# Retiming of the ScalarE side jobs (PSUM evacuation, projection copies, source-row copy) within the chunk loop of the fast path

A Trainium2 kernel in raw Bass, reviewed for correctness before it was run.

## The reference

~~~python
import numpy as np
import jax
import jax.numpy as jnp
def _softmax(x, axis=-1):
    return jax.nn.softmax(x, axis=axis)
def _gelu(x):
    return jax.nn.gelu(x, approximate=True)
def _silu(x):
    return jax.nn.silu(x)
def _sigmoid(x):
    return jax.nn.sigmoid(x)
def _layernorm(x, axis=-1, eps=1e-05):
    m = jnp.mean(x, axis=axis, keepdims=True)
    v = jnp.var(x, axis=axis, keepdims=True)
    return (x - m) / jnp.sqrt(v + eps)
def _scatter_add(tgt, idx, src, axis=0):
    return tgt.at[idx].add(src)
def _segment_sum(src, seg, n):
    return jax.ops.segment_sum(src, seg, n)
kernel_name = 'mk_adj_resnorm_d4_adj_r2_af7c5c'
def setup_inputs(seed: int=0):
    np.random.seed(seed)
    _w = jnp.asarray
    def _rec_inputs():
        import jax
        import jax.numpy as jnp
        _gk = jax.random.key(seed)
        x = -0.006082 + 1.001 * jax.random.normal(jax.random.fold_in(_gk, 1), (4096, 64), jnp.float32)
        _w = (1.0 + jnp.arange(4096, dtype=jnp.float32)) ** (-0.5)
        _w = _w / _w.mean()
        _pij = jnp.clip(0.000976562 * _w[:, None] * _w[None, :], 0.0, 1.0)
        _a = jax.random.uniform(jax.random.fold_in(_gk, 2), (4096, 4096)) < _pij
        adj = _a.astype(jnp.int32)
        return (x, adj)
    x, adj = _rec_inputs()
    def _L0_gnn_setup():
        import jax, jax.numpy as jnp
        import numpy as np
        ALPHA = 0.2
        NEG_INF = -9000000000000000.0
        key = jax.random.key(seed)
        k1, k2, k3, k4 = jax.random.split(key, 4)
        N, F_IN, F_OUT = (512, 64, 64)
        h = jax.random.normal(k1, (N, F_IN), dtype=jnp.float32)
        adj = jax.random.randint(k2, (N, N), 0, 2, dtype=jnp.int32)
        lim_W = 1.414 * np.sqrt(6.0 / (F_IN + F_OUT))
        W = jax.random.uniform(k3, (F_IN, F_OUT), minval=-lim_W, maxval=lim_W, dtype=jnp.float32)
        lim_a = 1.414 * np.sqrt(6.0 / (2 * F_OUT + 1))
        a = jax.random.uniform(k4, (2 * F_OUT, 1), minval=-lim_a, maxval=lim_a, dtype=jnp.float32)
        return {'h': h, 'adj': adj, 'W': W, 'a': a}
    _L0_gnn_all = _L0_gnn_setup()
    _L0_gnn_in = {k: v for k, v in _L0_gnn_all.items() if k in ('W', 'a')}
    del _L0_gnn_all
    def _L1_gnn_setup():
        import jax, jax.numpy as jnp
        import numpy as np
        N = 4096
        F_IN = 64
        F_OUT = 64
        NEG_SLOPE = 0.01
        MASK_FILL = -1000000000000.0
        key = jax.random.key(seed)
        k1, k2, k3, k4 = jax.random.split(key, 4)
        x = jax.random.normal(k1, (N, F_IN), dtype=jnp.float32)
        adj_matrix = jax.random.randint(k2, (N, N), 0, 2, dtype=jnp.int32)
        W = jax.random.normal(k3, (F_IN, F_OUT), dtype=jnp.float32) * (1.0 / np.sqrt(F_IN))
        a = jax.random.normal(k4, (2 * F_IN, 1), dtype=jnp.float32) * (1.0 / np.sqrt(2 * F_IN))
        return {'x': x, 'adj_matrix': adj_matrix, 'W': W, 'a': a}
    _L1_gnn_all = _L1_gnn_setup()
    _L1_gnn_in = {k: v for k, v in _L1_gnn_all.items() if k in ('W', 'a')}
    del _L1_gnn_all
    def _L2_gnn_setup():
        import jax, jax.numpy as jnp
        import numpy as np
        N = 4096
        D = 64
        NEG_INF = -9000000000000000.0
        LEAKY_SLOPE = 0.01
        key = jax.random.key(seed)
        k1, k2, k3 = jax.random.split(key, 3)
        h = jax.random.normal(k1, (N, D), dtype=jnp.float32)
        adj = jax.random.randint(k2, (N, N), 0, 2, dtype=jnp.int32)
        bound = float(np.sqrt(6.0 / (2 * D + 1)))
        a = jax.random.uniform(k3, (2 * D, 1), dtype=jnp.float32, minval=-bound, maxval=bound)
        return {'h': h, 'adj': adj, 'a': a}
    _L2_gnn_all = _L2_gnn_setup()
    _L2_gnn_in = {k: v for k, v in _L2_gnn_all.items() if k in ('a',)}
    del _L2_gnn_all
    def _L3_gnn_setup():
        import jax, jax.numpy as jnp
        import numpy as np
        ALPHA = 0.2
        NEG_BIG = jnp.float32(-9000000000000000.0)
        key = jax.random.key(seed)
        k1, k2, k3, k4 = jax.random.split(key, 4)
        N, F_IN, F_OUT = (4096, 64, 64)
        inputs = jax.random.normal(k1, (N, F_IN), dtype=jnp.float32)
        adj = jax.random.randint(k2, (N, N), 0, 2, dtype=jnp.int32)
        gain = 1.414
        lim_w = gain * np.sqrt(6.0 / (F_IN + F_OUT))
        W = jax.random.uniform(k3, (F_IN, F_OUT), dtype=jnp.float32, minval=-lim_w, maxval=lim_w)
        lim_a = gain * np.sqrt(6.0 / (2 * F_OUT + 1))
        a = jax.random.uniform(k4, (2 * F_OUT, 1), dtype=jnp.float32, minval=-lim_a, maxval=lim_a)
        return {'inputs': inputs, 'adj': adj, 'W': W, 'a': a}
    _L3_gnn_all = _L3_gnn_setup()
    _L3_gnn_in = {k: v for k, v in _L3_gnn_all.items() if k in ('W', 'a')}
    del _L3_gnn_all
    return {'x': x, 'adj': adj, 'L0_gnn_W': _L0_gnn_in['W'], 'L0_gnn_a': _L0_gnn_in['a'], 'L1_gnn_W': _L1_gnn_in['W'], 'L1_gnn_a': _L1_gnn_in['a'], 'L2_gnn_a': _L2_gnn_in['a'], 'L3_gnn_W': _L3_gnn_in['W'], 'L3_gnn_a': _L3_gnn_in['a']}
def reference(x, adj, L0_gnn_W, L0_gnn_a, L1_gnn_W, L1_gnn_a, L2_gnn_a, L3_gnn_W, L3_gnn_a):
    import jax
    import jax.numpy as jnp
    def _L0_gnn_ref(h, adj, W, a):
        import jax, jax.numpy as jnp
        import numpy as np
        ALPHA = 0.2
        NEG_INF = -9000000000000000.0
        F_OUT = W.shape[1]
        Wh = h @ W
        a1, a2 = (a[:F_OUT, 0], a[F_OUT:, 0])
        e = (Wh @ a1)[:, None] + (Wh @ a2)[None, :]
        e = jax.nn.leaky_relu(e, negative_slope=ALPHA)
        scores = jnp.where(adj > 0, e, jnp.float32(NEG_INF))
        attention = jax.nn.softmax(scores, axis=1)
        h_prime = attention @ Wh
        return jax.nn.elu(h_prime)
    def _L1_gnn_ref(x, adj_matrix, W, a):
        import jax, jax.numpy as jnp
        import numpy as np
        N = 4096
        F_IN = 64
        F_OUT = 64
        NEG_SLOPE = 0.01
        MASK_FILL = -1000000000000.0
        h = x @ W
        a1 = a[:F_OUT, 0]
        a2 = a[F_OUT:, 0]
        f1 = h @ a1
        f2 = h @ a2
        e = jax.nn.leaky_relu(f1[:, None] + f2[None, :], NEG_SLOPE)
        e = jnp.where(adj_matrix > 0, e, MASK_FILL)
        attention = jax.nn.softmax(e, axis=1)
        h_prime = attention @ h
        return jax.nn.elu(h_prime)
    def _L2_gnn_ref(h, adj, a):
        import jax, jax.numpy as jnp
        import numpy as np
        N = 4096
        D = 64
        NEG_INF = -9000000000000000.0
        LEAKY_SLOPE = 0.01
        a1 = a[:D, 0]
        a2 = a[D:, 0]
        src = h @ a1
        dst = h @ a2
        e = src[:, None] + dst[None, :]
        e = jnp.where(e > 0, e, LEAKY_SLOPE * e)
        e = jnp.where(adj > 0, e, NEG_INF)
        attention = jax.nn.softmax(e, axis=1)
        h_prime = attention @ h
        return h_prime
    def _L3_gnn_ref(inputs, adj, W, a):
        import jax, jax.numpy as jnp
        import numpy as np
        ALPHA = 0.2
        NEG_BIG = jnp.float32(-9000000000000000.0)
        Wh = inputs @ W
        F_out = W.shape[1]
        a_src = a[:F_out, 0]
        a_dst = a[F_out:, 0]
        e = (Wh @ a_src)[:, None] + (Wh @ a_dst)[None, :]
        e = jnp.where(e > 0, e, ALPHA * e)
        scores = jnp.where(adj > 0, e, NEG_BIG)
        attention = jax.nn.softmax(scores, axis=1)
        h_prime = attention @ Wh
        return jax.nn.elu(h_prime)
    x = _layernorm(x + _L0_gnn_ref(x, adj, L0_gnn_W, L0_gnn_a), axis=-1)
    x = _layernorm(x + _L1_gnn_ref(x, adj, L1_gnn_W, L1_gnn_a), axis=-1)
    x = _layernorm(x + _L2_gnn_ref(x, adj, L2_gnn_a), axis=-1)
    x = _layernorm(x + _L3_gnn_ref(x, adj, L3_gnn_W, L3_gnn_a), axis=-1)
    return x
_drawn_inputs = setup_inputs
def setup_inputs(seed=0):
    import zlib
    import numpy as np
    out = dict(_drawn_inputs(seed))
    spreads = {}
    factors = {}
    for name, (base, spread) in spreads.items():
        noise = np.random.default_rng([zlib.crc32(name.encode()), seed]).standard_normal(out[name].shape)
        drawn = base * np.exp(spread * noise) if base else spread * noise
        out[name] = jnp.asarray(drawn.astype(out[name].dtype))
    for name, factor in factors.items():
        out[name] = (out[name] * factor).astype(out[name].dtype)
    return out
~~~

## The kernel before

This version passed the check below.

Parts that the change does not touch are left out, as marked.

~~~python
from contextlib import ExitStack
import concourse.bass as bass
from concourse import mybir
from concourse.alu_op_type import AluOpType as ALU
ACT = mybir.ActivationFunctionType
AX_X = mybir.AxisListType.X
F32 = mybir.dt.float32
F16 = mybir.dt.float16
FP8 = mybir.dt.float8e4
U8 = mybir.dt.uint8
U32 = mybir.dt.uint32
I32 = mybir.dt.int32
RMAX = bass.bass_isa.ReduceOp.max
P = 128
N = 4096
D = 64
L = 4
NB = N // P
G = 8
GB = NB // G
GN = N // G
SLOPES = (0.2, 0.01, 0.01, 0.2)
HAS_ELU = (1.0, 1.0, 0.0, 1.0)
EPS = 1e-5
EDGE = 2.0
EDGE_BYTE = 64.0
EDGE_WORD = 0x40404040
S_COL, D_COL, H_COL = 0, 1, 2
PW = H_COL + D
EPI = 12
CT = 2
NC = NB // CT
ERING = 4
TRING = 8
SRING = 3
AHEAD = 12
VT = 4
NV = NB // VT
EARLY = 24
XPARTS = 4
BANKS = 7
F = D + 1
UP = 128.0
LOW = 4096.0
MAX_RANGE = 18.0
MAX_ABOVE = 2.0
MAX_SQUARE = 4761.0
K = 2.0 ** 40
ACT_TILES_FIRST = (2, 2, 1, 2)
ACT_TILES = (1, 2, 1, 2)
SETUP_AT, COPY_AT = (1, 2, 3, 4, 6), (7, 9)
SPREAD_AT, SROW_AT = (9, 10, 11, 12), 13
EVACUATE_AT = 3
HSUM_AT, HCOPY_AT = 1, 3
RECIP_AT, EXP_AT, ELU_AT, VARIANCE_AT = 8, 11, 11, 13
VARIANCE_SOON = 12
DMAX_AT, V_AT = 8, 11
SPLIT_AT, LOWS_AT = (12, 13, 14, 15), (14, 15)
SHIFT_AT, LOW6_AT = 8, 12
LATE_AT = 13
class Bag:
    pass
def place(nc, ctx):
    m = Bag()
    def sb(name, shape, dt):
        return ctx.enter_context(nc.sbuf_tensor(name, shape, dt))
    m.mask = sb("mask", [P, G, NB, GN], FP8)
    m.x = sb("x", [P, NB, D], F32)
    m.stage = sb("stage", [P, SRING, CT, GN], I32)
    m.proj = sb("proj", [P, NB, PW + 1], F32)
    m.shared = sb("shared", [P, 2 * VT * F], F32)
    m.xT = m.shared[0:D, 0:GN]
    m.t2 = m.shared[:, 0:GB * D].rearrange("p (b n) -> p b n", b=GB)
    m.squared = m.t2
    m.vals = sb("vals", [P, NB * 4 * F], F16)
    m.srow = sb("srow", [P, 2, GN], F32)
    m.steps = sb("steps", [P, TRING, CT, GN], FP8)
    m.edges = sb("edges", [P, ERING, 2, CT, GN], FP8)
    m.nd = sb("nd", [P, GB, F], F32)
    m.sums = sb("sums", [P, 4, GB, F], F32)
    low = m.sums[:, 2:4, :, :].rearrange("p a b n -> p (a b n)")
    m.t0 = low[:, 0:GB * F].rearrange("p (b n) -> p b n", b=GB)
    m.t1 = low[:, GB * F:GB * (F + D)].rearrange("p (b n) -> p b n", b=GB)
    m.small = sb("small", [P, 8, GB], F32)
    m.halfneg = sb("halfneg", [P, GB], F32)
    m.ident = sb("ident", [P, P], F32)
    m.ones = sb("ones", [P, P], F32)
    m.wall = sb("wall", [D, L, PW], F32)
    m.par = sb("par", [P, L, 2], F32)
    m.wcur = sb("wcur", [D, PW], F32)
    m.pcur = sb("pcur", [P, 2], F32)
    m.hsum = sb("hsum", [P, F], F32)
    m.cols = sb("cols", [P, 9, NB], F32)
    m.stats = sb("stats", [P, 32], F32)
    m.bad = sb("bad", [P, 1], I32)
    m.ps = ctx.enter_context(nc.psum_tensor("ps", [P, 8, 512], F32))
    return m
def apart(eng, turn):
    if not isinstance(turn, int):
        eng.nop(nofuse=True)
def general(nc, m, x, out):
    with ExitStack() as ctx:
        def sem(name):
            return ctx.enter_context(nc.semaphore("g_" + name))
        x_loaded = sem("x_loaded")
        par_ready = sem("par_ready")
        xT_in_psum = sem("xT_in_psum")
        xT_ready = sem("xT_ready")
        proj_in_psum = sem("proj_in_psum")
        proj_ready = sem("proj_ready")
        hsum_in_psum = sem("hsum_in_psum")
        hsum_ready = sem("hsum_ready")
        dneg_ready = sem("dneg_ready")
        dmin_ready = sem("dmin_ready")
        dve_step = sem("dve_step")
        acc_step = sem("acc_step")
        accT_in_psum = sem("accT_in_psum")
        chain = sem("chain")
        rows_in_psum = sem("rows_in_psum")
        rows_ready = sem("rows_ready")
        low_ready = sem("low_ready")
        score_ready = sem("score_ready")
        exp_ready = sem("exp_ready")
        prob_ready = sem("prob_ready")
        prob_used = sem("prob_used")
        epi = epilogue_semaphores(sem)
        out_done = sem("out_done")
        f = m.vals[:].bitcast(F32)
        def region(k, n=1):
            return f[:, k * GN:(k + n) * GN]
        acc = region(0)
        rows = region(1, 2).rearrange("p (r i) -> p r i", r=2)
        score = region(3, 2).rearrange("p (r i) -> p r i", r=2)
        prob = region(5, 2).rearrange("p (r i) -> p r i", r=2)
        stage = m.stage[:].bitcast(F32).rearrange("p a t n -> p (a t) n")
        diag = stage[:, 0:2, :]
        cols = stage[:, 2, :]
        dshift = cols[:, 0:NB]
        dslope = cols[:, NB:2 * NB]
        dneg = cols[:, 2 * NB:3 * NB]
        dnegmax = cols[:, 3 * NB:3 * NB + 1]
        dmin_neg = cols[:, 3 * NB + 1:3 * NB + 2]
        mu, q, top, r1, r2, q2 = (cols[:, 4 * NB + GB * k:4 * NB + GB * (k + 1)] for k in range(6))
        mask8 = m.mask[:].bitcast(U8)
        slope = m.pcur[:, 0:1]
        scol = m.proj[:, :, S_COL]
        dcol = m.proj[:, :, D_COL]
        block = ctx.enter_context(nc.Block())
        @block.tensor
        def _(pe):
            bad = pe.value_load(m.bad[0:1, 0:1], min_val=0, max_val=1)
            with pe.If(bad > 0):
                with pe.Fori(0, L) as l:
                    pe.wait_ge(par_ready, l + 1)
                    apart(pe, l)
                    pe.wait_ge(epi.x_ready, l * G + 1)
                    apart(pe, l)
                    for c in range(G):
                        if c >= 1:
                            pe.wait_ge(xT_ready, l * G + c)
                            apart(pe, l)
                        for b in range(GB):
                            last = nc.tensor.transpose(m.ps[0:D, 0, b * P:(b + 1) * P], m.x[:, c * GB + b, :], m.ident[:])
                        last.then_inc(xT_in_psum, 1)
                        pe.wait_ge(xT_ready, l * G + c + 1)
                        apart(pe, l)
                        if c >= 1:
                            pe.wait_ge(proj_ready, l * G + c)
                            apart(pe, l)
                        for b in range(GB):
                            last = nc.tensor.matmul(m.ps[:, 1, b * PW:(b + 1) * PW], m.xT[:, b * P:(b + 1) * P], m.wcur[:],
                                                    start=b == 0, stop=b == GB - 1, skip_group_check=True)
                        last.then_inc(proj_in_psum, 1)
                    pe.wait_ge(proj_ready, l * G + G)
                    apart(pe, l)
                    for b in range(NB):
                        last = nc.tensor.matmul(m.ps[:, 2, 0:D + 1], m.ones[:], m.proj[:, b, H_COL:],
                                                start=b == 0, stop=b == NB - 1)
                    last.then_inc(hsum_in_psum, 1)
                    with pe.Fori(0, G) as g:
                        k = l * G + g
                        pe.wait_ge(acc_step, k * NB + NB)
                        apart(pe, k)
                        for b in range(GB):
                            last = nc.tensor.transpose(m.ps[:, 3, b * P:(b + 1) * P], acc[:, b * P:(b + 1) * P], m.ident[:])
                        last.then_inc(accT_in_psum, 1)
                        pe.wait_ge(chain, k * 7 + 7)
                        apart(pe, k)
                        for r in range(2):
                            last = nc.tensor.matmul(m.ps[:, 4 + r, :], m.ones[:], diag[:, r, :], start=True, stop=True)
                        last.then_inc(rows_in_psum, 1)
                        def products(t, first):
                            for u in range(2):
# ... lines 194 to 444 left out
def fast(nc, m, x_in, adjT, ws, wTs, avecs, out):
    with ExitStack() as ctx:
        def sem(name):
            return ctx.enter_context(nc.semaphore("f_" + name))
# ... lines 449 to 498 left out
        ROW = 5
# ... lines 500 to 517 left out
        def values32(k, first):
            flat = m.sums[:] if first else m.stage[:].bitcast(F32)
            flat = flat.rearrange("p a b n -> p (a b n)")
            n = k % slots(first)
            return flat[:, n * VT * 2 * F:(n + 1) * VT * 2 * F].rearrange("p (t n) -> p t n", t=VT)
        def slots(first):
            return 2 if first else 4
        def dm_step(l, part):
            return 3 * l - 1 + part
# ... lines 527 to 531 left out
        def act_tiles(c, first):
            return ACT_TILES[c % 4] if not first else ACT_TILES_FIRST[c % 4]
        def dve_steps(l, g, c, first):
            def made(first, chunks):
                return sum(act_tiles(n, first) < CT for n in range(chunks))
            here = g * made(first, NC) + made(first, c + 1)
            return here if first else (l - 1) * (G * made(False, NC)) + (G * made(True, NC) + here)
        def d_column(g, last_layer):
            return dlast if g == G - 1 and not last_layer else dneg
        @block.sync
        def _(sp):
# ... lines 543 to 563 left out
        def _(pe):
            pe.wait_ge(w_loaded, 160)
            pe.wait_ge(ident_ready, 1)
            for l in range(L):
                wt = m.ident[0:D, 0:D] if l == 2 else wT[:, (0, 1, None, 2)[l], :]
                last = nc.tensor.matmul(m.ps[0:D, 0, 2 * l:2 * l + 2], wt, avec[:, l, :], start=True, stop=True,
                                        skip_group_check=True)
# ... lines 571 to 615 left out
            def spread_next(g, b):
                block_j = (g + 1) % G * GB + b
                done = spread(m.proj[:, block_j, S_COL:S_COL + 1], 7, b)
                if b == GB - 1:
                    done.then_inc(srow_in_psum, 1)
            def layer(l, first, last_layer):
                if first:
                    spread_dmax(l)
                for g in range(G):
                    set_up = not last_layer if g >= 2 else g == 0 and not first
                    j = l * G + g - 2
                    for c in range(NC):
# ... lines 628 to 635 left out
                        for t, b in tiles:
# ... lines 637 to 641 left out
                            elif t == 0 and not first:
                                pe.wait_ge(sums_read, l * NB - GB + block_i % GB + 1 if block_i < GB else l * NB)
                                apart(pe, l)
                            i = slice(b * P, (b + 1) * P)
# ... lines 646 to 654 left out
                        if g == 1 and c == HSUM_AT:
# ... lines 656 to 664 left out
                                                      start=b == 0, stop=b == GB - 1)
                            hs.then_inc(hsum_in_psum, 1)
                        if set_up and c in SETUP_AT:
                            if c == SETUP_AT[0]:
                                pe.wait_ge(srow_ready, l * G + g)
                                apart(pe, l)
                            if c == SETUP_AT[0] and g == 2:
                                pe.wait_ge(hsum_ready, l + 1)
                                apart(pe, l)
                            setup(j, (g - 2) % G, SETUP_AT.index(c), l if g >= 2 else l - 1)
                        if g == G - 1 and not last_layer and c == DMAX_AT:
                            spread_dmax(l + 1)
                        if c in SPREAD_AT and not (g == G - 1 and last_layer):
                            if c == SPREAD_AT[0]:
                                if not first or g >= 1:
                                    pe.wait_ge(srow_ready, l * G + g)
                                    apart(pe, l)
                                if set_up:
                                    pe.wait_ge(proj_ready, j + 1)
                                    apart(pe, j)
                                if g == 1:
                                    pe.wait_ge(hsum_ready, l + 1)
                                    apart(pe, l)
                                if g == G - 1 or first and g == 0:
                                    pe.wait_ge(shift_ready, l + 2 if g else 1)
                                    apart(pe, l)
                            spread_next(g, SPREAD_AT.index(c))
                        if g == 0 and not first and c == LATE_AT:
                            pe.wait_ge(srow_ready, l * G + 1)
                            apart(pe, l)
                            for step in range(GB + 1):
                                setup(l * G - 1, G - 1, step, l - 1)
            layers(pe, layer)
            pe.wait_ge(bad_ready, 1)
            nc.tensor.matmul(m.ps[:, 7, 0:1], m.ones[:], bad, start=True, stop=True).then_inc(bad_in_psum, 1)
        @block.scalar
        def _(act):
            def copy_proj(g, bank):
                return nc.scalar.copy(m.proj[:, g * GB:(g + 1) * GB, 0:PW],
                                      m.ps[:, bank, 0:GB * PW].rearrange("p (b n) -> p b n", b=GB))
            def squares(g):
                return nc.scalar.activation(m.squared, m.proj[:, g * GB:(g + 1) * GB, H_COL:PW], ACT.Square,
                                            accum_out=fsquare[:, g:g + 1])
            def steps(l, g, c, first, last_layer):
                n = (l * G + g) * NC + c
                if not first or n >= TRING:
                    act.wait_ge(edges_ready, n - TRING + 1)
                    apart(act, n)
                if c == 0 and first and g == 0:
                    act.wait_ge(i_srow_ready, 1)
                elif c == 0:
                    act.wait_ge(srow_ready, l * G + g)
                    apart(act, l)
                if first and g == 0 and c == 0:
                    act.wait_ge(dm_ready, 1)
                elif not first and g == 0 and c * CT in (0, EARLY, EARLY + GB):
                    act.wait_ge(dm_ready, dm_step(l, (0, EARLY, EARLY + GB).index(c * CT)))
                    apart(act, l)
                if g == G - 1 and not last_layer and c == 0:
                    act.wait_ge(dlast_ready, l + 1)
                    apart(act, l)
                for u in range(act_tiles(c, first)):
                    t = c * CT + u
                    last = nc.scalar.activation(m.steps[:, c % TRING, u, :], m.srow[:, g % 2, :], ACT.Relu, scale=-1.0,
                                                bias=d_column(g, last_layer)[:, t:t + 1], saturate=False)
                last.then_inc(step_act, 1)
            for g in range(0, G, 2):
                act.wait_ge(i_xT_in_psum, g + 1)
                nc.scalar.copy(xT_all[:, g * GN:(g + 1) * GN], m.ps[0:D, g, :]).then_inc(i_xT_ready[0], 1)
            for g in range(G):
                act.wait_ge(i_proj_in_psum, g + 1)
                copy_proj(g, g).then_inc(i_proj_ready, 1)
            for g in range(G):
                act.wait_ge(i_proj_ready, g + 1)
                if g >= 1:
                    act.wait_ge(square_ready, g)
                squares(g).then_inc(square_ready, 1)
            def make_v(l, part, first):
                t = slice(0, NB) if first else (slice(0, EARLY), slice(EARLY, EARLY + GB), slice(EARLY + GB, NB))[part]
                act.wait_ge(dm_ready, 1 if first else dm_step(l, part))
                apart(act, l)
                nc.scalar.activation(v[:, t], dm[:, t], ACT.Exp)
                nc.scalar.activation(vs[:, t], dm[:, t], ACT.Exp, scale=slope).then_inc(exp_ready, 1)
                act.wait_ge(exp_ready, 1 if first else dm_step(l, part))
                apart(act, l)
                nc.scalar.activation(m.cols[:, 3:5, t], m.cols[:, 3:5, t], ACT.Copy, scale=UP * LOW).then_inc(v_ready, 1)
            def split(l, k, first):
                n = l * NV + k
                act.wait_ge(val_ready, n + 1)
                apart(act, n)
                if k < EARLY // VT and not first:
                    act.wait_ge(edges_used, (l * G - 1) * (NC - 1) + 2 * k + 2)
                    apart(act, l)
                nc.scalar.activation(vals[:, k * VT:(k + 1) * VT, 0:2, :].rearrange("p t k n -> p t (k n)"),
                                     values32(k, first), ACT.Copy, scale=1.0 / LOW).then_inc(high_ready, 1)
            def row_exponentials(l):
                act.wait_ge(row_step, l * ROW + 3)
                apart(act, l)
                nc.scalar.activation(u, u, ACT.Exp)
                nc.scalar.activation(us, us, ACT.Exp).then_inc(u_ready, 1)
            def evacuate(k, g):
                if not isinstance(k, int) or k >= 1:
                    act.wait_ge(epi.x_ready, k)
                    apart(act, k)
                for b in range(GB):
                    act.wait_ge(sums_in_psum, k * GB + b + 1)
                    apart(act, k)
                    nc.scalar.copy(m.sums[:, :, b, :], m.ps[:, (g * GB + b) % BANKS, 0:4 * F].rearrange(
                        "p (n f) -> p n f", n=4)).then_inc(sums_read, 1)
            def copies(l, j, g, step):
                if step == 0:
                    act.wait_ge(xT_in_psum, j + 1)
                    apart(act, j)
                    act.wait_ge(square_ready, j + G)
                    apart(act, j)
                    nc.scalar.copy(m.xT, m.ps[0:D, 7, :]).then_inc(xT_ready, 1)
                if step == 1:
                    act.wait_ge(proj_in_psum, j + 1)
                    apart(act, j)
                    if g == 0:
                        act.wait_ge(row_step, l * ROW + ROW)
                        apart(act, l)
                        act.wait_ge(hpart_step, l * G + G)
                        apart(act, l)
                    copy_proj(g, 7).then_inc(proj_ready, 1)
                    act.wait_ge(proj_ready, j + 1)
                    apart(act, j)
                    squares(g).then_inc(square_ready, 1)
                    act.wait_ge(square_ready, j + G + 1)
                    apart(act, j)
            def copy_srow(l, g):
                act.wait_ge(srow_in_psum, l * G + g + 1)
                apart(act, l)
                nc.scalar.activation(m.srow[:, (g + 1) % 2, :], m.ps[:, 7, :], ACT.Copy, scale=K).then_inc(srow_ready, 1)
            def layer(l, first, last_layer):
                for g in range(G):
                    k = l * G + g - 1
                    early = g == G - 1 and not last_layer
                    for c in range(NC):
                        steps(l, g, c, first, last_layer)
                        if c == SROW_AT and not (g == G - 1 and last_layer):
                            copy_srow(l, g)
                        if g == 0 and first:
                            if c == 0:
                                make_v(l, 0, True)
                                split(l, 0, True)
                            if c % 2 == 0 and c // 2 + 1 < NV:
                                split(l, c // 2 + 1, True)
                            if c == NC - 2:
                                row_exponentials(l)
                            continue
                        if g == 0 and c < 2:
                            split(l, EARLY // VT - 2 + c, False)
                        if c == EVACUATE_AT:
                            evacuate(k, (g - 1) % G)
                        if g == 1 and c == HCOPY_AT:
                            act.wait_ge(hsum_in_psum, l + 1)
                            apart(act, l)
                            nc.scalar.copy(m.hsum[:], m.ps[:, 7, 256:256 + F]).then_inc(hsum_ready, 1)
                        if c in COPY_AT and g == 0:
                            copies(l - 1, k - 1, G - 2, COPY_AT.index(c))
                        if c in COPY_AT and g >= 2 and not last_layer:
                            copies(l, k - 1, g - 2, COPY_AT.index(c))
                        if g == 0 and c == V_AT:
                            make_v(l, 1, False)
                        if early and c == V_AT:
                            make_v(l + 1, 0, False)
                        if early and c in SPLIT_AT:
                            split(l + 1, SPLIT_AT.index(c), False)
                        if c == EXP_AT:
                            epilogue_exp(nc, act, m, epi, k)
                        if g == 0 and c == V_AT + 1:
                            split(l, NV - 2, False)
                        if g == 0 and c == LATE_AT:
                            for step in range(2):
                                copies(l - 1, k, G - 1, step)
                            make_v(l, 2, False)
                            split(l, NV - 1, False)
                    if g == 0 and not first:
                        row_exponentials(l)
            layers(act, layer)
            evacuate(L * G - 1, G - 1)
            epilogue_exp(nc, act, m, epi, L * G - 1)
        @block.vector
        def _(dve):
            nc.vector.memset(m.ones[:], 1.0)
            nc.vector.memset(m.halfneg[:], -0.5)
            nc.vector.memset(m.proj[:, :, PW], 1.0)
            nc.vector.memset(bad, 0.0)
            for l in range(L):
                nc.vector.memset(m.par[:, l, 0:1], SLOPES[l])
                last = nc.vector.memset(m.par[:, l, 1:2], HAS_ELU[l])
            last.then_inc(const_ready, 1)
            dve.wait_ge(const_ready, 1)
            def make_mask(n):
                if n < G * NC:
                    c = n % NC
                    dve.wait_ge(adj_loaded[n % SRING], 16 * (n // SRING + 1))
                    nc.vector.tensor_scalar(m.mask[:, n // NC, c * CT:(c + 1) * CT, :], m.stage[:, n % SRING, :, :],
                                            0, EDGE, ALU.is_gt, ALU.mult, saturate=False).then_inc(masked, 1)
            def param(col, l):
                return nc.vector.tensor_copy(m.pcur[:, col:col + 1],
                                             m.par[:, bass.ds(l, 1), col:col + 1].rearrange("p a n -> p (a n)"))
            def weights(l):
                return nc.vector.tensor_copy(m.wcur[:], m.wall[:, bass.ds(l, 1), :].rearrange("p a n -> p (a n)"))
            dve.wait_ge(ident_ready, 1)
            nc.vector.tensor_copy(m.wall[:, 2, H_COL:], m.ident[0:D, 0:D])
            param(0, 0)
            param(1, 0)
            dve.wait_ge(w_loaded, 160)
            dve.wait_ge(wa_in_psum, 1)
            for c in range(2):
                last = nc.vector.tensor_copy(m.wall[:, :, c], m.ps[0:D, 0, 0:2 * L].rearrange(
                    "p (l c) -> p l c", c=2)[:, :, c])
            last.then_inc(wa_ready, 1)
            dve.wait_ge(wa_ready, 1)
            weights(0).then_inc(w_ready, 1)
            for g in range(1, G, 2):
                dve.wait_ge(i_xT_in_psum, g + 1)
                nc.vector.tensor_copy(xT_all[:, g * GN:(g + 1) * GN], m.ps[0:D, g, :]).then_inc(i_xT_ready[1], 1)
            for n in range(AHEAD // 2):
                make_mask(n)
            dve.wait_ge(i_srow_in_psum, 1)
            nc.vector.tensor_scalar(m.srow[:, 0, :], m.ps[:, 0, :], K, None, ALU.mult).then_inc(i_srow_ready, 1)
            for n in range(AHEAD // 2, AHEAD):
                make_mask(n)
            def find_dmax(blocks):
                nc.vector.tensor_reduce(dmax, m.proj[:, 0:blocks, D_COL], op=ALU.max, axis=AX_X
                                        ).then_inc(dmax_ready, 1)
            def find_shift(l):
                dve.wait_ge(dmax_in_psum, l + 1)
                apart(dve, l)
                nc.vector.tensor_reduce(shift, m.ps[:, 7, 0:P], op=ALU.max, axis=AX_X).then_inc(shift_ready, 1)
                dve.wait_ge(shift_ready, l + 1)
                apart(dve, l)
            def subtract_shift(t):
                nc.vector.tensor_scalar(dneg[:, t], m.proj[:, t, D_COL], -K, None, ALU.mult)
                nc.vector.tensor_scalar(dm[:, t], m.proj[:, t, D_COL], shift, None, ALU.subtract).then_inc(dm_ready, 1)
            def low_part(l, k, first):
                n = l * NV + k
                dve.wait_ge(high_ready, n + 1)
                apart(dve, n)
                nc.vector.scalar_tensor_tensor(
                    vals[:, k * VT:(k + 1) * VT, 2:4, :].rearrange("p t k n -> p t (k n)"),
                    vals[:, k * VT:(k + 1) * VT, 0:2, :].rearrange("p t k n -> p t (k n)"),
                    -LOW, values32(k, first), ALU.mult, ALU.add).then_inc(low_ready, 1)
            def row_factors(l):
                nc.vector.tensor_scalar(q, m.proj[:, :, S_COL], shift, None, ALU.add).then_inc(row_step, 1)
                nc.vector.tensor_reduce(edge_cases[:, 0:1], dm, op=ALU.max, axis=AX_X)
                dve.wait_ge(row_step, l * ROW + 1)
                apart(dve, l)
                nc.vector.scalar_tensor_tensor(top, q, slope, q, ALU.mult, ALU.max).then_inc(row_step, 1)
                nc.vector.tensor_reduce(edge_cases[:, 1:2], dm, op=ALU.min, axis=AX_X)
                dve.wait_ge(row_step, l * ROW + 2)
                apart(dve, l)
                nc.vector.scalar_tensor_tensor(us, q, slope, top, ALU.mult, ALU.subtract)
                nc.vector.tensor_tensor(u, q, top, ALU.subtract).then_inc(row_step, 1)
                nc.vector.tensor_reduce(edge_cases[:, 2:3], fsquare, op=ALU.max, axis=AX_X).then_inc(row_step, 1)
                dve.wait_ge(row_step, l * ROW + 4)
                apart(dve, l)
                nc.vector.tensor_scalar(over[:, 0:1], edge_cases[:, 0:1], MAX_ABOVE, bad, ALU.is_gt, ALU.max)
                nc.vector.tensor_scalar(over[:, 1:2], edge_cases[:, 1:2], -MAX_RANGE, None, ALU.is_lt)
                nc.vector.tensor_scalar(over[:, 2:3], edge_cases[:, 2:3], MAX_SQUARE, None, ALU.is_gt
                                        ).then_inc(row_step, 1)
                dve.wait_ge(row_step, l * ROW + 5)
                apart(dve, l)
                nc.vector.tensor_reduce(bad, over, op=ALU.max, axis=AX_X)
            def low_factors(l):
                dve.wait_ge(u_ready, l + 1)
                apart(dve, l)
                nc.vector.tensor_scalar(q, u, 1.0 / LOW, None, ALU.mult)
                nc.vector.tensor_scalar(top, us, 1.0 / LOW, None, ALU.mult).then_inc(factors_ready, 1)
            def steps(l, g, c, first, last_layer):
                n = (l * G + g) * NC + c
                if c == 0 and not (first and g == 0):
                    dve.wait_ge(srow_ready, l * G + g)
                    apart(dve, l)
                if act_tiles(c, first) < CT:
                    if not first or n >= TRING:
                        dve.wait_ge(edges_ready, n - TRING + 1)
                        apart(dve, l)
                    for u in range(act_tiles(c, first), CT):
                        t = c * CT + u
                        last = nc.vector.tensor_scalar(m.steps[:, c % TRING, u, :], m.srow[:, g % 2, :],
                                                       d_column(g, last_layer)[:, t:t + 1], EDGE, ALU.is_lt, ALU.mult,
                                                       saturate=False)
                    last.then_inc(step_dve, 1)
            def edges(l, g, c, first):
# ... lines 953 to 968 left out
                nc.vector.tensor_tensor(edges32[:, slot, 1, :, :], steps32[:, tslot, :, :], mask32[:, g, t, :],
                                        ALU.bitwise_and).then_inc(edges_ready, 1)
            def layer(l, first, last_layer):
                if first:
                    dve.wait_ge(i_proj_ready, G)
# ... lines 974 to 980 left out
                for g in range(G):
                    k = l * G + g - 1
                    early = g == G - 1 and not last_layer
                    for c in range(NC):
                        if first:
                            make_mask(g * NC + c + AHEAD)
                        late = g == 0 and not first and c == LATE_AT
                        if late:
                            edges(l, g, c, first)
# ... lines 990 to 993 left out
                            apart(dve, l)
                        if g == G - 2 and c == NC - 2 and not last_layer:
                            dve.wait_ge(dlast_ready, l + 1)
                            apart(dve, l)
                        if c < NC - 1:
                            steps(l, g, c + 1, first, last_layer)
                        elif g < G - 1:
                            steps(l, g + 1, 0, first, last_layer)
                        elif not last_layer:
                            dve.wait_ge(dm_ready, dm_step(l + 1, 0))
                            apart(dve, l)
# ... lines 1005 to 1015 left out
                        if g == 0 and not first:
# ... lines 1017 to 1024 left out
                            if c == LOW6_AT:
                                low_part(l, NV - 2, False)
                                param(1, l)
                            if c == LATE_AT:
                                low_part(l, NV - 1, False)
                            if c == NC - 1:
                                dve.wait_ge(square_ready, l * G + G)
                                apart(dve, l)
                                row_factors(l)
                                if not last_layer:
                                    weights(l + 1).then_inc(w_ready, 1)
                        if g == 1 and c == 0:
                            low_factors(l)
                        if g == G - 3 and c == 0 and not last_layer:
                            nc.vector.tensor_copy(dlast, dneg).then_inc(dlast_ready, 1)
                        if early:
# ... lines 1041 to 1050 left out
                        if not first or g >= 1:
                            if c == RECIP_AT:
                                epilogue_recip(nc, dve, m, epi, k)
                            if c == ELU_AT:
                                epilogue_elu(nc, dve, m, epi, k)
                            if c == (VARIANCE_AT if g >= 1 else VARIANCE_SOON):
                                epilogue_variance(nc, dve, m, epi, k)
            layers(dve, layer)
# ... lines 1059 to 1067 left out
        def _(pool):
# ... lines 1069 to 1073 left out
            def values(l, k, first):
                n = l * NV + k
                t = slice(k * VT, (k + 1) * VT)
                part = 0 if k < EARLY // VT else k - EARLY // VT + 1
                pool.wait_ge(v_ready, 1 if first else dm_step(l, part))
                apart(pool, l)
                if k >= slots(first) or not first:
# ... lines 1081 to 1086 left out
            def sum_features(l):
                for g in range(1, G):
                    a = m.proj[:, 0:GB, H_COL:] if g == 1 else hpart
                    if g >= 2:
                        pool.wait_ge(hpart_step, l * G + g - 1)
                        apart(pool, l)
                    nc.gpsimd.tensor_tensor(hpart, a, m.proj[:, g * GB:(g + 1) * GB, H_COL:], ALU.add
                                            ).then_inc(hpart_step, 1 if g < G - 1 else 2)
            def add_sums(k, g):
                pool.wait_ge(sums_read, (k + 1) * GB)
# ... lines 1097 to 1105 left out
                nc.gpsimd.tensor_tensor(m.nd[:], m.sums[:, 0, :, :], m.sums[:, 1, :, :], ALU.add
                                        ).then_inc(epi.nd_ready, 1)
            def layer(l, first, last_layer):
                for g in range(G):
                    k = l * G + g - 1
                    early = g == G - 1 and not last_layer
                    if g == 0 and first:
                        for n in range(NV):
# ... lines 1114 to 1151 left out
def kernel(x, adj, L0_gnn_W, L0_gnn_a, L1_gnn_W, L1_gnn_a, L2_gnn_a, L3_gnn_W, L3_gnn_a):
# ... lines 1153 to 1162 left out
    for name, value in given.items():
        a = _np.ascontiguousarray(value)
        arrays[f"in_{name}_dram"] = a
        args.append(nc.dram_tensor(f"in_{name}_dram", a.shape, _mybir.dt.from_np(a.dtype), kind="ExternalInput").ap())
    out = nc.dram_tensor("out_0_dram", (4096, 64), _mybir.dt.float32, kind="ExternalOutput").ap()
# ... lines 1168 to 1171 left out
~~~

## The change

The fast path interleaves ScalarE's step tiles with side jobs, each pinned to a chunk number within a 16-chunk group. This version moves the sums evacuation, the two projection copies and the source-row copy one or two chunks later. TensorE should then already have produced what they read, so ScalarE keeps making steps instead of waiting. Group 0 keeps its source-row copy at `LATE_AT`, because the late set-up there needs that copy first.

~~~diff
--- before.py
+++ after.py
@@ -47,11 +47,11 @@
 MAX_SQUARE = 4761.0
 K = 2.0 ** 40
 ACT_TILES_FIRST = (2, 2, 1, 2)
 ACT_TILES = (1, 2, 1, 2)
-SETUP_AT, COPY_AT = (1, 2, 3, 4, 6), (7, 9)
-SPREAD_AT, SROW_AT = (9, 10, 11, 12), 13
-EVACUATE_AT = 3
+SETUP_AT, COPY_AT = (1, 2, 3, 4, 6), (8, 10)
+SPREAD_AT, SROW_AT = (9, 10, 11, 12), 15
+EVACUATE_AT = 4
 HSUM_AT, HCOPY_AT = 1, 3
 RECIP_AT, EXP_AT, ELU_AT, VARIANCE_AT = 8, 11, 11, 13
 VARIANCE_SOON = 12
 DMAX_AT, V_AT = 8, 11
@@ -801,9 +801,9 @@
                     k = l * G + g - 1
                     early = g == G - 1 and not last_layer
                     for c in range(NC):
                         steps(l, g, c, first, last_layer)
-                        if c == SROW_AT and not (g == G - 1 and last_layer):
+                        if c == (SROW_AT if g >= 1 else LATE_AT) and not (g == G - 1 and last_layer):
                             copy_srow(l, g)
                         if g == 0 and first:
                             if c == 0:
                                 make_v(l, 0, True)
~~~

## The check

The check is the build for the chip, then a run in the instruction-level simulator with its race detector on. The run must end, and the outputs must be finite and agree with the reference within bounds. The ways it can end:

A. it passes
B. a data race: two accesses to the same memory (SBUF, PSUM or DRAM) that nothing orders, a PSUM bank conflict among them
C. a semaphore race: a wait that different increments can meet, or an increment or clear that is not ordered with a wait and can change what the wait sees
D. deadlock or hang: instructions wait on each other for ever, whether the build finds the cycle, the simulator stops, or the run times out
E. NaN or inf turns up in an output or on the way
F. wrong values: finite, but they differ from the reference by more than the check allows
G. a read of memory that was never written or still holds another tile's data, or an access out of bounds
H. the build refuses the kernel: no space, an operand or instruction that the hardware rules do not allow, or a check of the builder such as low-precision accumulation
I. the chip stops the program with an error

## The review, before the run

The arithmetic, tiles, semaphores and increments are unchanged. Only ScalarE's program order moves, so the question is whether any cross-engine wait now points forward in that order. `NC` is 16, `GB` 4, `BANKS` 7, `TRING` 8 and `ERING` 4.

**Source-row copy, 13 to 15.** `copy_srow` waits on `srow_in_psum`, which PE raises at c = 12. PE needs edges 0..12, and ScalarE has issued steps 0..15 by then. VectorE needs `srow_ready` at c = 15 for `steps(l, g + 1, 0, ...)`. ScalarE's `steps` at chunk 15 needs edges only through chunk 7. No cycle.

In group 0 of later layers, PE's late set-up at c = 13 waits for `srow_ready` at `l * G + 1`. ScalarE's late `copies` wait for that set-up. A copy at 15 would hang there, but `SROW_AT if g >= 1 else LATE_AT` keeps it at 13, ahead of `copies`. Safe.

In the last group, the splits at chunks 12 to 14 now precede the copy. They wait on values and on `edges_used` from early chunks of the same group. Safe.

**`srow` double buffer.** The write to `m.srow[:, (g + 1) % 2, :]` comes later than before, behind the same `srow_in_psum` wait. No new race.

**Projection copies, (7, 9) to (8, 10).** The final set-up step at PE c = 6 presumably waits for `xT_ready`, now raised at ScalarE chunk 8. Reaching chunk 8 needs only edge 0 of the group, and chunk 10 only edge 2. PE's spread at c = 9 waits for `proj_ready`, which follows PE c = 6. In group 0, `make_v` at 11 still follows the copy at 10. Safe.

**Evacuation, 3 to 4.** `sums_read` is raised only inside `evacuate`. Its consumers are Pool's `add_sums` and PE's reuse of the sums banks. Block `block_i` sits in bank `block_i % BANKS`.

In group 1, blocks 4, 5 and 6 use banks 4, 5 and 6. Block 7 returns to bank 0, which still holds block 0's sum. The omitted branch before `elif t == 0 and not first` must therefore hold PE at t = 0 of block 7 until `sums_read >= l * NB + 1`. Without it, bank 0 would be overwritten before it was read. That count comes from `evacuate(k, 0)`, which ScalarE runs in group 1 at `c == EVACUATE_AT`.

ScalarE has another job in group 1: at `c == HCOPY_AT`, which is still 3, it does `act.wait_ge(hsum_in_psum, l + 1)`. PE raises that at `g == 1 and c == HSUM_AT`, after its tiles for chunks 0 and 1.

With both constants at 3, `evacuate` stood first in the loop body. It released bank 0, PE passed chunks 0 and 1, and the feature sum arrived. With 4 against 3, the order is reversed. In layer 0, group 1:
- ScalarE at chunk 3 waits for `hsum_in_psum >= 1`; `sums_read` is still 0.
- PE at chunk 0, block 7, waits for `sums_read >= 1`, so it never reaches the sum at c = 1.
- VectorE fills the four edge slots, then waits for chunk 0's slot.
- Pool waits in `add_sums` for `sums_read >= 4`.

ScalarE is in order and cannot pass its wait to reach chunk 4. This is an unsatisfiable set of waits, which the Trainium skill's "Debugging Trainium Hangs" lists as a cause of hangs.

The escape would be a hidden `tiles` list that defers block 7 past PE chunk 1. Evidence is against it: the visible `elif` already lets chunk 0 of a later layer stall on evacuation. The `edges_used` count `(l * G - 1) * (NC - 1) + 2 * k + 2` reads as one increment per chunk, with only the last chunk excepted.

**Other ordering.** `epi.x_ready >= k` at evacuation refers to the preceding epilogue, whose exponential ScalarE has already issued, at chunk 11 of the group before. The reciprocal at VectorE c = 8 and the exponential at ScalarE 11 still follow chunk 4. Shapes, dtypes and numerics are untouched.

Least trusted place: `EVACUATE_AT = 4` against `HCOPY_AT = 3` in group 1.

A 9%, B 2%, C 1%, D 85%, E 0.5%, F 1%, G 0.5%, H 0.5%, I 0.5%.

Forecast: D

## The result

The version deadlocked.

~~~text
DeadlockException: Deadlock detected!
simulate(): machine quiescent with 52 timeline(s) still parked — deadlock:
  core 0 I-10698: parked on SemWait { wait: SyncWait { sync_type: semaphore, id: 147, ant_name: Some("f_edges_used"), wait_mode: sem_ge_imm, wait_value: Some(16), wait_reg: None }, receive_overhead_ns: 11 }
  core 0 I-14929: parked on SemWait { wait: SyncWait { sync_type: semaphore, id: 143, ant_name: Some("f_hsum_ready"), wait_mode: sem_ge_imm, wait_value: Some(1), wait_reg: None }, receive_overhead_ns: 8 }
  core 0 I-169: parked on SemWait { wait: SyncWait { sync_type: semaphore, id: 114, ant_name: Some("f_masked"), wait_mode: sem_ge_imm, wait_value: Some(34), wait_reg: None }, receive_overhead_ns: 0 }
  core 0 I-8243: parked on SemWait { wait: SyncWait { sync_type: semaphore, id: 142, ant_name: Some("f_hsum_in_psum"), wait_mode: sem_ge_imm, wait_value: Some(1), wait_reg: None }, receive_overhead_ns: 8 }
  core 0 I-8245: parked on DeviceAcquire { device: Engine { engine: Activation, component: WAIT_STAGE }, role: OTHER, parts: DeviceParts { mask: 65535, mode: 0 } }
  core 0 I-8246: parked on DeviceAcquire { device: Engine { engine: Activation, component: WAIT_STAGE }, role: OTHER, parts: DeviceParts { mask: 65535, mode: 0 } }
  core 0 I-8248: parked on DeviceAcquire { device: Engine { engine: Activation, component: WAIT_STAGE }, role: OTHER, parts: DeviceParts { mask: 65535, mode: 0 } }
  core 0 I-8250: parked on DeviceAcquire { device: Engine { engine: Activation, component: WAIT_STAGE }, role: OTHER, parts: DeviceParts { mask: 65535, mode: 0 } }
  core 0 I-8252: parked on DeviceAcquire { device: Engine { engine: Activation, component: WAIT_STAGE }, role: OTHER, parts: DeviceParts { mask: 65535, mode: 0 } }
  core 0 I-8254: parked on DeviceAcquire { device: Engine { engine: Activation, component: WAIT_STAGE }, role: OTHER, parts: DeviceParts { mask: 65535, mode: 0 } }
  core 0 I-8256: parked on DeviceAcquire { device: Engine { engine: Activation, component: WAIT_STAGE }, role: OTHER, parts: DeviceParts { mask: 65535, mode: 0 } }
  core 0 I-8257: parked on DeviceAcquire { device: Engine { engine: Activation, component: WAIT_STAGE }, role: OTHER, parts: DeviceParts { mask: 65535, mode: 0 } }
  core 0 I-8264: parked on DeviceAcquire { device: Engine { engine: Activation, component: ISSUE_QUEUE }, role: OTHER, parts: DeviceParts { mask: 65535, mode: 0 } }
  core 0 I-859: parked on DeviceAcquire { device: Engine { engine: PE, component: WAIT_STAGE }, role
~~~

## The repair

A later version passed the same check. Against the failing version:

~~~diff
--- before.py
+++ after.py
@@ -45,19 +45,19 @@
 MAX_RANGE = 18.0
 MAX_ABOVE = 2.0
 MAX_SQUARE = 4761.0
 K = 2.0 ** 40
 ACT_TILES_FIRST = (2, 2, 1, 2)
 ACT_TILES = (1, 2, 1, 2)
 SETUP_AT, COPY_AT = (1, 2, 3, 4, 6), (8, 10)
 SPREAD_AT, SROW_AT = (9, 10, 11, 12), 15
 EVACUATE_AT = 4
-HSUM_AT, HCOPY_AT = 1, 3
+HSUM_AT, HCOPY_AT = 1, 4
 RECIP_AT, EXP_AT, ELU_AT, VARIANCE_AT = 8, 11, 11, 13
 VARIANCE_SOON = 12
 DMAX_AT, V_AT = 8, 11
 SPLIT_AT, LOWS_AT = (12, 13, 14, 15), (14, 15)
 SHIFT_AT, LOW6_AT = 8, 12
 LATE_AT = 13
 class Bag:
     pass
 def place(nc, ctx):
~~~

## Why

**The lines.** Only `EVACUATE_AT = 4` matters, set against the unchanged `HSUM_AT, HCOPY_AT = 1, 3`. In ScalarE's `layer`, the loop body tests `if c == EVACUATE_AT:` before `if g == 1 and c == HCOPY_AT:`. With both constants at 3, one trip ran the evacuation first and then waited for the feature sum. With 4 against 3, group 1 waits for the feature sum at chunk 3 and evacuates only at chunk 4.

**Code order, layer 0.**
- ScalarE runs no evacuation in group 0, because `if g == 0 and first:` ends in `continue`. Its first evacuation is the one in group 1, so `sums_read` is 0 until chunk 4 of that group.
- ScalarE at group 1, chunk 3 does `act.wait_ge(hsum_in_psum, l + 1)`, that is, at least 1.
- PE raises that semaphore at `if g == 1 and c == HSUM_AT:`, after its tiles of group 1, chunks 0 and 1.
- With `BANKS = 7`, blocks 0 to 6 have banks of their own. Block 7, the last of group 1, falls in bank 0, where block 0's sum still lies. PE cannot start block 7 until `sums_read` shows that bank 0 has been read.

So ScalarE at chunk 3 waits for PE's chunk 1. PE, at block 7 in chunk 0, waits for ScalarE's chunk 4. ScalarE's queue is in order, so neither moves.

**The message.**
- I-8243 is the ScalarE wait, `f_hsum_in_psum` at least 1. Later ScalarE instructions queue behind it on `WAIT_STAGE`.
- I-10698 waits for `f_edges_used` at 16. The factor `(NC - 1)` in `split` implies 15 increments per group, so 16 means group 1's chunk 0 has been used. PE never finished that chunk. With `ERING = 4`, this fits VectorE wanting a slot for chunk 4.
- I-169 waits for `f_masked` at 34. In group 1, chunk 4, `make_mask(g * NC + c + AHEAD)` gets n = 16 + 4 + 12 = 32, the 33rd mask. That places VectorE in the same trip, if the loads in the left-out SP block wait once per mask.
- I-14929 waits for `f_hsum_ready` at 1, which ScalarE raises only after the blocked copy. It is a victim.

**The repair.** The changed line is `HSUM_AT, HCOPY_AT = 1, 4`. In one trip at chunk 4 the evacuation again comes first. It raises `sums_read`, PE passes block 7 and chunk 1, and the feature sum arrives. This removes the cycle; it does not merely silence the check. `COPY_AT` at (8, 10), `SROW_AT = 15` and the `LATE_AT` condition stay as they were in a version that passes, and none of them had changed the order by layer 0, group 1, chunk 3: there `COPY_AT` and `SROW_AT` have not yet been reached, and group 0's copy still ran at 13. Putting `EVACUATE_AT` back to 3 with those other moves kept should also restore the order (not run).

**Not settled.** The listing breaks off inside a line. It shows I-859 queued at PE's `WAIT_STAGE`, but not the PE wait ahead of it. PE's guard for layer 0 is among the left-out lines. That it sits at block 7 and waits on `sums_read` is inferred from `BANKS`, the visible `elif` for later layers, and the one-constant repair. The engine of I-14929 is not printed.

## On a chip

Yes. The two waits depend on each other through program order on two engines, so a chip would hang too and the run would end in an execution timeout. This rests on the code's order and on the Trainium skill's "Debugging Trainium Hangs", which lists unsatisfiable semaphore waits as a cause of hangs; it was not run on a chip.

## The review in hindsight

The review was right in letter and cause. The deciding step was comparing the moved constant with one that did not move: "With 4 against 3, the order is reversed." It backed this with the bank count (block 7 returns to bank 0). It then tested the one escape, a deferred last block, against the visible `elif` and the `edges_used` formula. The tool shows the wait of its first bullet: `f_hsum_in_psum` at 1; the value of `sums_read` is not printed. The wait for `f_edges_used` at 16 agrees with its reading of one increment per chunk except the last.

One detail was stated more firmly than the visible code allowed: "Pool waits in `add_sums` for `sums_read >= 4`." The printed part of the listing shows no such wait. It does show I-14929 on `f_hsum_ready` at 1. The only visible waits on that semaphore are PE waits later than the point where PE is stuck, so a Pool wait in left-out lines is likely. Pool is outside the cycle either way, so the forecast does not suffer.

The moves it called safe stayed in the version that passed.

## What to carry to other kernels

When a job is moved to a later slot in an in-order engine's loop, list the jobs that it now falls behind and ask whether any of them waits for something that the moved job must release first. Two jobs with the same slot number still have an order, given by the loop body, and changing one of the two numbers can reverse it. Follow the chain through buffer reuse with real counts: here seven banks against eight blocks in two groups made an evacuation a precondition for a feature sum that looks unrelated to it.
